# A change to a kernel

A Trainium2 kernel in raw Bass. Each change is traced through the code before it is run; then its result is given, and at the end why.

## The inputs

From the reference program:

~~~python
kernel_name = 'mk_adj_preln_d4_adj_r2_848ea0'
~~~

The reference program's inputs, by name, type and shape:

~~~text
x: float32 [64, 128, 384]
adj: float32 [64, 128, 128]
L0_gnn_Wq: float32 [384, 384]
L0_gnn_bq: float32 [384]
L0_gnn_Wk: float32 [384, 384]
L0_gnn_bk: float32 [384]
L0_gnn_Wv: float32 [384, 384]
L0_gnn_bv: float32 [384]
L0_gnn_beta: float32 []
L1_gnn_W_left: float32 [384, 384]
L1_gnn_b_left: float32 [384]
L1_gnn_W_self: float32 [384, 384]
L1_gnn_b_self: float32 [384]
L1_gnn_W_right: float32 [384, 384]
L1_gnn_b_right: float32 [384]
L1_gnn_gamma: float32 [384]
L1_gnn_beta: float32 [384]
L2_gnn_Wl: float32 [2, 384, 384]
L2_gnn_bl: float32 [2, 384]
L2_gnn_Ws: float32 [2, 384, 384]
L2_gnn_bs: float32 [2, 384]
L2_gnn_Wr: float32 [2, 384, 384]
L2_gnn_br: float32 [2, 384]
L2_gnn_ln_w: float32 [2, 384]
L2_gnn_ln_b: float32 [2, 384]
L3_gnn_Wq: float32 [384, 384]
L3_gnn_Wk: float32 [384, 384]
L3_gnn_Wv: float32 [384, 384]
L3_gnn_bv: float32 [384]
L3_gnn_Wo: float32 [384, 384]
L3_gnn_bo: float32 [384]
~~~

## The kernel

This version passes the check below. Parts that the changes do not touch are left out, as marked.

~~~python
from contextlib import ExitStack
import numpy as np
import concourse.bass as bass
from concourse import mybir
F32 = mybir.dt.float32
F16 = mybir.dt.float16
I32 = mybir.dt.int32
ALU = mybir.AluOpType
ACT = mybir.ActivationFunctionType
AX = mybir.AxisListType
G = 64
P = 128
D = 384
C = D // P
H = 12
HD = D // H
# ... lines 17 to 27 left out
class Turn:
    def __init__(self, eng, phase, t, values=None):
        self.eng, self.phase, self.t, self.values = eng, phase, t, values
# ... lines 31 to 39 left out
    def done(self, k=0, each=1, base=None):
        base = self.phase.base if base is None else base
# ... lines 42 to 54 left out
    def __init__(self, base=0, first=2, last=2, after=0):
        self.base, self.first, self.last, self.after = base, first, last, after
# ... lines 57 to 69 left out
class TwoLayerPhase(Phase):
# ... lines 71 to 79 left out
    def run(self, eng, step):
        for t in range(self.first):
            step(Turn(eng, self, t))
        with eng.Fori(self.first // 2 + 1, G - 1) as i:
            values = {"i": i}
            step(Turn(eng, self, (2, -1), values))
            step(Turn(eng, self, (2, 0), values))
        for t in range(self.tasks - self.last, self.tasks + self.after):
            step(Turn(eng, self, t))
def wait(eng, sem, value):
    if isinstance(value, int) and value <= 0:
        return
    eng.wait_ge(sem, value)
# ... lines 93 to 96 left out
def build(nc, ins, out):
    with ExitStack() as ctx:
        def sb(stack, name, shape, dt=F32):
            return stack.enter_context(nc.sbuf_tensor(name, shape, dt))
        semaphores = {}
        def sem(name):
            if name not in semaphores:
                semaphores[name] = ctx.enter_context(nc.semaphore(name))
            return semaphores[name]
        banks = [ctx.enter_context(nc.psum_tensor(f"bank{b}", [P, 512], F32)) for b in range(8)]
        x = sb(ctx, "x", [P, G, D])
        raw = sb(ctx, "raw_weights", [P, 6, C, D])
        raw_bias = sb(ctx, "raw_bias", [P, 10, D])
# ... lines 110 to 118 left out
        scale = sb(ctx, "weight_scale", [P, 4])
        unscale = sb(ctx, "weight_unscale", [P, 4])
        tables_ready = sem("tables_ready")
        weights_loaded = sem("weights_loaded")
        weights_asked = [0]
        w_chain, w_reduced, w_all_max, w_scaled = sem("w_chain"), sem("w_reduced"), sem("w_all_max"), sem("w_scaled")
        w_turned, w_hi_ready, w_lo_ready = sem("w_turned"), sem("w_hi"), sem("w_lo")
        w_bias, w_kept = sem("w_bias"), sem("w_kept")
        def wait_apart(eng, *awaited):
            eng.wait_ge(tables_ready, 1)
            for semaphore, value in awaited:
                wait(eng, semaphore, value)
        class Weights:
            count = {"phases": 0, "turned": 0, "split": 0, "chain": 0, "kept": 0, "bias": 0}
            def __init__(self, matrices, biases, groups, transposed):
                self.matrices, self.biases, self.groups, self.transposed = matrices, biases, groups, transposed
                self.group_of = {k: g for g, (ms, _) in enumerate(groups) for k in ms}
                self.work = [(k, c) for k in sorted(self.group_of) for c in range(C)]
                self.to_reduce = [(g, n, raw[:, k]) for g, (ms, _) in enumerate(groups) for n, k in enumerate(ms)]
                self.to_reduce += [(g, len(ms), raw_bias[:, bs[0]:bs[-1] + 1]) for g, (ms, bs) in enumerate(groups) if bs]
                self.to_load = [(raw[:, k], src.rearrange("(c p) n -> p c n", p=P)) for k, src in enumerate(matrices)]
                self.to_load += [(raw_bias[:, k] if src.shape[-1] > 1 else raw_bias[:, k, 0:1], src.partition_broadcast(P))
                                 for k, src in enumerate(biases)]
                self.begun = False
            def load(self, sp, number=None):
                for dst, src in self.to_load[:number]:
                    sp.dma_start(dst, src).then_inc(weights_loaded, 16)
                    weights_asked[0] += 16
                del self.to_load[:number]
                self.all_loaded = weights_asked[0]
            def link(self, dve, ins_):
                self.count["chain"] += 1
                ins_.then_inc(w_chain, 1)
                dve.wait_ge(w_chain, self.count["chain"])
            def largest(self, dve, number=None):
# ... lines 154 to 156 left out
                    dve.wait_ge(weights_loaded, self.all_loaded)
                last = None
                for g, n, src in self.to_reduce[:number]:
                    last = dve.tensor_reduce(amax[:, g, n:n + 1], src, AX.XY, ALU.max, apply_absolute_value=True)
                del self.to_reduce[:number]
                if last:
                    self.link(dve, last)
            def begin(self, w_hi, w_lo, keeps):
                self.w_hi, self.w_lo = w_hi, w_lo
                self.n_prepared, self.n_turned, self.n_split = (self.count[k] for k in ("phases", "turned", "split"))
                self.count["phases"] += 1
                self.count["split"] += len(self.work)
                self.count["turned"] += len(self.work) if self.transposed else 0
                self.count["kept"] += keeps
                self.bias_before = self.count["bias"]
                self.all_split, self.all_kept = self.count["split"], self.count["kept"]
            def ready(self, eng):
                eng.wait_ge(w_lo_ready, self.all_split)
                eng.wait_ge(w_kept, self.all_kept)
            def find_scales(self, dve):
                self.largest(dve)
                dve.tensor_reduce(gmax[:, :], amax[:, :, :], AX.X, ALU.max).then_inc(w_reduced, 1)
                dve.wait_ge(w_all_max, self.n_prepared + 1)
                self.link(dve, dve.tensor_scalar(pow2[:, :].bitcast(I32), gall[:, :].bitcast(I32), EXPONENT, None,
                                                 ALU.bitwise_and))
                self.link(dve, dve.tensor_scalar(pow2[:, :], pow2[:, :], 2.0 ** -60, None, ALU.max))
                self.link(dve, dve.reciprocal(scale[:, :], pow2[:, :]))
                dve.tensor_scalar(scale[:, :], scale[:, :], TOP, None, ALU.mult)
                dve.tensor_scalar(unscale[:, :], pow2[:, :], 1.0 / TOP, None, ALU.mult).then_inc(w_scaled, 1)
                dve.wait_ge(w_scaled, self.n_prepared + 1)
            def find_largest_of_all(self, pool):
                pool.wait_ge(w_reduced, self.n_prepared + 1)
                pool.partition_all_reduce(gall[:, :], gmax[:, :], P, bass.bass_isa.ReduceOp.max).then_inc(w_all_max, 1)
            def _source(self, n, k, c):
                return banks[n % 6][:, 0:D] if self.transposed else raw[:, k, c]
            def split_low(self, dve):
                for n, (k, c) in enumerate(self.work):
                    dve.wait_ge(w_hi_ready, self.n_split + n + 1)
                    g = self.group_of[k]
                    dve.scalar_tensor_tensor(out=self.w_lo[:, k, c], in0=self._source(n, k, c), scalar=scale[:, g:g + 1],
                                             in1=self.w_hi[:, k, c], op0=ALU.mult, op1=ALU.subtract).then_inc(w_lo_ready, 1)
            def split_high(self, act):
                act.wait_ge(w_scaled, self.n_prepared + 1)
                for n, (k, c) in enumerate(self.work):
# ... lines 201 to 203 left out
                    act.activation(self.w_hi[:, k, c], self._source(n, k, c), ACT.Copy,
                                   scale=scale[:, g:g + 1]).then_inc(w_hi_ready, 1)
            def turn(self, pe):
                pe.wait_ge(weights_loaded, self.all_loaded)
                for n, (k, c) in enumerate(self.work):
                    if n >= 6:
                        pe.wait_ge(w_lo_ready, self.n_split + n - 5)
                    for e in range(C):
                        mm = pe.transpose(banks[n % 6][:, c128(e)], raw[:, k, e, c128(c)], ident[:, :])
                    mm.then_inc(w_turned, 1)
            def bias_rows_high(self, act, rows, parts):
                act.wait_ge(w_scaled, self.n_prepared + 1)
                for n, biases, g in parts:
                    act.activation(rows[:, n:n + len(biases)], raw_bias[:, biases[0]:biases[-1] + 1], ACT.Copy,
                                   scale=scale[:, g:g + 1]).then_inc(w_bias, 1)
                    self.count["bias"] += 1
            def bias_rows_low(self, dve, rows, parts):
                dve.wait_ge(w_bias, self.bias_before + len(parts))
                for n, biases, g in parts:
                    low = rows[32:33, n:n + len(biases)]
                    dve.scalar_tensor_tensor(out=low, in0=raw_bias[32:33, biases[0]:biases[-1] + 1],
                                             scalar=scale[32:33, g:g + 1], in1=low, op0=ALU.mult,
                                             op1=ALU.subtract).then_inc(w_kept, 1)
        def make_tables(pool):
            made = sem("tables_made")
# ... lines 229 to 237 left out
            pool.affine_select(out=ident[:, :], in_=ident[:, :], compare_op=ALU.not_equal, fill=1.0,
                               base=0, pattern=[[-1, P]], channel_multiplier=1)
            pool.affine_select(out=beside[:, 0, :], in_=beside[:, 0, :], compare_op=ALU.is_gt, fill=0.0,
                               base=0, pattern=[[-1, P]], channel_multiplier=1)
            pool.affine_select(out=beside[:, 1, :], in_=beside[:, 1, :], compare_op=ALU.is_gt, fill=0.0,
                               base=0, pattern=[[1, P]], channel_multiplier=-1).then_inc(tables_ready, 1)
        def attention(tag, weights, last_layer, next_weights, extras, bias_rows=None, v_bias=None, minus_beta=None, out_bias=None):
            w_hi, w_lo = weights.w_hi, weights.w_lo
            with ExitStack() as s:
# ... lines 247 to 251 left out
                bias = sb(s, f"{tag}_minus_score_bias", [P, 2, P])
# ... lines 253 to 305 left out
                phase = Phase(G, first=4, after=2) if last_layer else Phase(0, last=4, after=2)
                def hTs(n_, k, c):
                    return hT[0][:, n_.slot(k), c128(c)], hT[1][:, n_.slot(k), c128(c)]
                with nc.Block() as block:
                    @block.sync
                    def _(sp):
# ... lines 312 to 319 left out
                        def write(n_, k):
                            before, ready = n_.done(k - 1, 16, base=0), n_.done(k, base=0)
                            wait_apart(sp, (out_written, before), (result_ready, ready))
                            sp.dma_start(out[n_.graph(k)], result[:, n_.slot(k), :]).then_inc(out_written, 16)
                        def step(n_):
# ... lines 325 to 335 left out
                            if next_weights and isinstance(n_.t, int) and n_.t < 2:
                                weights.ready(sp)
# ... lines 338 to 340 left out
                        phase.run(sp, step)
# ... lines 342 to 344 left out
                    def _(pool):
# ... lines 346 to 350 left out
                        def norm(n_, k):
# ... lines 352 to 355 left out
                            pool.tensor_tensor(ln[:, 1:2], ve[:, 1:2], ln[:, 0:1], ALU.mult).then_inc(ln_ready, 1)
                        def add_to_x(n_, k):
                            wait(pool, attended_ready, n_.done(k))
                            wait(pool, x_done, n_.done(k - 1))
                            pool.tensor_tensor(xsum[:, :], attended[:, :], v_bias[:, :], ALU.add).then_inc(xsum_ready, 1)
# ... lines 361 to 363 left out
                        def add_out_bias(n_, k):
                            wait_apart(pool, (result_ready, n_.done(k - 1, base=0)))
                            pool.tensor_tensor(xsum[:, :], x[:, n_.graph(k), :], out_bias[:, :], ALU.add).then_inc(xsum_ready, 1)
                        def fold_scores(n_):
                            wait(pool, max_ready[C - 1], n_.done())
                            wait(pool, quarter_ready, n_.done(-1, base=0))
                            pool.tensor_tensor(half[:, :, :], scores[:, :, 0:P // 2], scores[:, :, P // 2:P],
                                               ALU.add).then_inc(half_ready, 1)
                            wait(pool, half_ready, n_.done(base=0))
                            wait(pool, ssum_ready, n_.done(-1, base=0))
                            pool.tensor_tensor(quarter[:, :, :], half[:, :, 0:P // 4], half[:, :, P // 4:P // 2],
                                               ALU.add).then_inc(quarter_ready, 1)
                        def step(n_):
                            if isinstance(n_.t, int) and n_.t == 0:
# ... lines 378 to 383 stand in the diff
                            if n_.has(2):
                                norm(n_, 2)
                            if last_layer and n_.has(0):
                                fold_scores(n_)
                        phase.run(pool, step)
                    @block.scalar
                    def _(act):
                        act.preload_act_table(ACT.Exp)
                        act.wait_ge(tables_ready, 1)
                        def normed(n_, k):
                            wait_apart(act, (ln_ready, n_.done(k)), (hT_psum, n_.done(k - 1)))
                            act.activation(h[:, :], x[:, n_.graph(k), :], ACT.Relu, bias=ln[:, 1:2],
                                           scale=ln[:, 0:1]).then_inc(h_ready, 1)
# ... lines 397 to 400 left out
                        def exponents(n_, k, c):
                            wait(act, max_ready[c], n_.done(k))
                            wait(act, pT_psum[c], n_.done(k - 2))
                            for i in range(HC * c, HC * c + HC):
                                last = act.activation(probs[:, n_.slot(k), i, :], scores[:, i, :], ACT.Exp,
                                                      bias=nmax[:, n_.slot(k), i:i + 1], scale=-1.0)
                            last.then_inc(probs_ready[c], 1)
                        def q_split(n_, k):
                            wait(act, q_psum, n_.done(k))
                            act.activation(qT[0][:, :], q_bank[:, 0:D], ACT.Copy, scale=q_unscale[:, 0:1]).then_inc(q_hi, 1)
                        def k_split(n_, k):
                            wait(act, k_psum, n_.done(k))
                            act.activation(kT[0][:, :], k_bank[:, 0:D], ACT.Copy, scale=unscale[:, 1:2]).then_inc(k_hi, 1)
# ... lines 414 to 422 left out
                        def o_split(n_, k):
                            wait(act, oT_psum, n_.done(k, base=0))
# ... lines 425 to 459 left out
                    def _(dve):
# ... lines 461 to 503 left out
                        def score_sums(n_, k):
                            wait(dve, quarter_ready, n_.done(k, base=0))
                            dve.tensor_reduce(ssum[:, :], quarter[:, :, :], AX.X, ALU.add).then_inc(ssum_ready, 1)
                        def nonzero_sums(n_, k):
                            wait(dve, ssum_ready, n_.done(k, base=0))
                            dve.tensor_scalar(nonzero[:, :], ssum[:, :], 0.0, None, ALU.not_equal).then_inc(nonzero_ready, 1)
                        def kept_rows(n_, k):
                            wait(dve, nonzero_ready, n_.done(k, base=0))
                            dve.scalar_tensor_tensor(out=keep[:, n_.slot(k), :], in0=nmax[:, n_.slot(k), :], scalar=0.0,
                                                     in1=nonzero[:, :], op0=ALU.not_equal, op1=ALU.max).then_inc(keep_ready, 1)
                        def q_split(n_, k):
                            wait(dve, q_hi, n_.done(k))
                            dve.scalar_tensor_tensor(out=qT[1][:, :], in0=q_bank[:, 0:D], scalar=q_unscale[:, 0:1],
                                                     in1=qT[0][:, :], op0=ALU.mult, op1=ALU.subtract).then_inc(q_lo, 1)
                        def k_split(n_, k):
                            wait(dve, k_hi, n_.done(k))
                            dve.scalar_tensor_tensor(out=kT[1][:, :], in0=k_bank[:, 0:D], scalar=unscale[:, 1:2],
                                                     in1=kT[0][:, :], op0=ALU.mult, op1=ALU.subtract).then_inc(k_lo, 1)
                        def v_split(n_, k):
                            wait(dve, v_hi, n_.done(k))
                            dve.tensor_tensor(v[1][:, n_.slot(k), :, 0:HD], v_bank[:, 0:D].rearrange("p (h e) -> p h e", h=H),
                                              v[0][:, n_.slot(k), :, 0:HD], ALU.subtract).then_inc(v_lo, 1)
                        def p_split(n_, k, c):
                            wait(dve, pT_hi[c], n_.done(k))
                            hs = slice(HC * c, HC * c + HC)
                            dve.tensor_tensor(pT[1][:, hs, :], pT_banks[c][:, :].rearrange("p (h q) -> p h q", h=HC),
                                              pT[0][:, hs, :], ALU.subtract).then_inc(pT_lo[c], 1)
# ... lines 531 to 533 left out
                        def row_scales(n_, k):
                            wait(dve, rsum_ready, n_.done(k))
                            if last_layer:
                                wait(dve, keep_ready, n_.done(k, base=0))
                                dve.scalar_tensor_tensor(out=rnorm[:, :], in0=rsum[:, :], scalar=unscale[:, 2:3],
                                                         in1=keep[:, n_.slot(k), :], op0=ALU.mult, op1=ALU.mult).then_inc(rnorm_ready, 1)
                            else:
                                dve.tensor_scalar(rnorm[:, :], rsum[:, :], unscale[:, 2:3], None, ALU.mult).then_inc(rnorm_ready, 1)
                        def attend(n_, k):
                            wait(dve, rnorm_ready, n_.done(k))
                            wait(dve, oT_psum if last_layer else xsum_ready, n_.done(k - 1, base=0))
                            dve.tensor_tensor(attended[:, :].rearrange("p (h e) -> p h e", h=H), pv[:, :, 0:HD],
                                              rnorm[:, :].unsqueeze(2).to_broadcast([P, H, HD]), ALU.mult).then_inc(attended_ready, 1)
                        def o_split(n_, k):
                            wait(dve, oT_hi, n_.done(k, base=0))
                            dve.tensor_tensor(oT[1][:, :], oT_bank[:, 0:D], oT[0][:, :], ALU.subtract).then_inc(oT_lo, 1)
                        def add_result(n_, k):
                            wait(dve, o_psum, n_.done(k, base=0))
                            wait(dve, xsum_ready, n_.done(k))
                            wait(dve, out_written, n_.done(k - 2, 16, base=0))
                            dve.scalar_tensor_tensor(out=result[:, n_.slot(k), :], in0=o_bank[:, 0:D], scalar=unscale[:, 3:4],
                                                     in1=xsum[:, :], op0=ALU.mult, op1=ALU.add).then_inc(result_ready, 1)
                        def step(n_):
                            if isinstance(n_.t, int) and n_.t == 0:
                                for k in (0, 1):
                                    stats(n_, k)
                                    mean_var(n_, k)
                                    var_eps(n_, k)
                                turned_lo(n_, 0)
                                weights.find_scales(dve)
# ... lines 564 to 572 stand in the diff
                                k_split(n_, 0)
                            if n_.has(-2):
                                row_sums(n_, -2)
                            if n_.has(1):
# ... lines 577 to 606 left out
                            if last_layer and n_.has(-1):
                                kept_rows(n_, -1)
                            if last_layer and n_.has(-2):
                                add_result(n_, -2)
                            if n_.has(-1):
                                for c in range(C):
# ... lines 613 to 621 left out
                    def _(pe):
                        pe.wait_ge(tables_ready, 1)
                        def turn_h(n_, k):
                            wait(pe, hT_lo, n_.done(k - 1))
                            if last_layer:
                                wait(pe, result_ready, n_.done(k - 4, base=0))
# ... lines 628 to 631 left out
                        def project_turned(n_, k, w, bank, ready):
# ... lines 633 to 640 left out
                            mm.then_inc(ready, 1)
                        def project_v(n_, k):
                            wait(pe, v_lo, n_.done(k - 1))
                            if last_layer:
                                wait(pe, oT_lo, n_.done(k - 2, base=0))
                            for c in range(C):
                                mm = three_products(pe, v_bank[:, 0:D], hTs(n_, k, c), (w_hi[:, 2, c], w_lo[:, 2, c]),
                                                    first=c == 0, last=c == C - 1)
                            mm.then_inc(v_psum, 1)
                        def score(n_):
                            wait_apart(pe, (q_lo, n_.done()), (k_lo, n_.done()))
                            for m in range(C):
                                for a, b in ((0, 0), (0, 1), (1, 0)):
                                    for j in range(HC):
                                        rows = slice(HD * j, HD * j + HD)
                                        mm = pe.matmul(s_banks[j][:, c128(m)], qT[a][rows, c128(m)], kT[b][rows, c128(m)],
# ... lines 657 to 663 left out
                        def attend(n_, k):
                            wait(pe, v_lo, n_.done(k))
                            for c in range(C):
# ... lines 667 to 673 left out
                        def turn_o(n_, k):
                            wait(pe, attended_ready, n_.done(k))
                            wait(pe, v_lo, n_.done(k + 1 if n_.has(k + 1) else k))
                            for c in range(C):
                                mm = pe.transpose(oT_bank[:, c128(c)], attended[:, c128(c)], ident[:, :])
                            mm.then_inc(oT_psum, 1)
                        def project_out(n_, k):
                            wait(pe, oT_lo, n_.done(k, base=0))
                            if n_.has(k + 3):
                                wait(pe, hT_lo, n_.done(k + 3))
                            for c in range(C):
                                mm = three_products(pe, o_bank[:, 0:D], (oT[0][:, c128(c)], oT[1][:, c128(c)]),
                                                    (w_hi[:, 3, c], w_lo[:, 3, c]), first=c == 0, last=c == C - 1)
                            mm.then_inc(o_psum, 1)
                        def step(n_):
# ... lines 689 to 698 stand in the diff
                                project_turned(n_, 0, 1, k_bank, k_psum)
                            if n_.has(0):
                                score(n_)
# ... lines 702 to 709 left out
                            if n_.has(0):
                                wait(pe, max_ready[C - 1], n_.done())
                            if n_.has(-1):
                                for c in range(C):
# ... lines 714 to 723 left out
                        phase.run(pe, step)
# ... lines 725 to 732 left out
        def directed(tag, phase, graph_base, weights, extras, bias_rows, tables, next_weights):
            w_hi, w_lo = weights.w_hi, weights.w_lo
            with ExitStack() as s:
# ... lines 736 to 775 left out
                with nc.Block() as block:
                    @block.sync
                    def _(sp):
                        def step(n_):
# ... lines 780 to 783 left out
                            if isinstance(n_.t, int) and 1 <= n_.t < phase.first:
                                weights.ready(sp)
                                next_weights.load(sp, None if n_.t == phase.first - 1 else 2)
                        phase.run(sp, step)
                    @block.gpsimd
                    def _(pool):
                        pool.wait_ge(tables_ready, 1)
                        def norm(n_, k):
# ... lines 792 to 795 left out
                            pool.tensor_tensor(ln[:, 1:2], ve[:, 1:2], ln[:, 0:1], ALU.mult).then_inc(d["ln_ready"], 1)
                        def ctx_norm(n_, k):
# ... lines 798 to 801 left out
                            pool.tensor_tensor(cln[:, 1:2], cve[:, 1:2], cln[:, 0:1], ALU.mult).then_inc(d["cln_ready"], 1)
                        def sides_lo(n_):
                            wait(pool, d["a_hi"], n_.done())
                            pool.tensor_tensor(sidesv[1][:, :, :], sides[:, :, :], sidesv[0][:, :, :],
                                               ALU.subtract).then_inc(d["a_lo"], 1)
                        def right_lo(n_):
                            wait(pool, d["r_hi"], n_.done())
                            pool.tensor_tensor(rightv[1][:, :], right[:, :], rightv[0][:, :], ALU.subtract).then_inc(d["r_lo"], 1)
                        def gain(n_, k):
                            wait(pool, d["o_ready"], n_.done(k))
                            wait(pool, d["tail_ready"], n_.done(k - 1))
                            pool.tensor_tensor(og[:, :], o[:, :], tables[n_.kind(k)][0], ALU.mult).then_inc(d["gained"], 1)
# ... lines 814 to 819 left out
                                    wait(pool, d["x_done"], n_.graph_done(k - 1, graph_base))
                            pool.tensor_tensor(ob[:, :], og[:, :], tables[n_.kind(k)][1], ALU.add).then_inc(d["tail_ready"], 1)
                        def step(n_):
                            if isinstance(n_.t, int) and n_.t == 0:
# ... lines 824 to 829 stand in the diff
                            if n_.has(0):
                                sides_lo(n_)
                                right_lo(n_)
                            if n_.has(-1):
# ... lines 834 to 837 left out
                        phase.run(pool, step)
                    @block.scalar
                    def _(act):
                        act.preload_act_table(ACT.Exp)
                        act.wait_ge(tables_ready, 1)
                        def normed(n_, k):
                            wait_apart(act, (d["ln_ready"], n_.graph_done(k, graph_base)), (d["hT_psum"], n_.done(k - 1)))
                            act.activation(h[:, :], x[:, n_.graph(k), :], ACT.Relu, bias=ln[:, 1:2],
                                           scale=ln[:, 0:1]).then_inc(d["h_ready"], 1)
# ... lines 847 to 849 left out
                        def exponent(n_):
                            wait(act, d["nmax_ready"], n_.done())
                            wait(act, d["den_ready"], n_.done(-1))
                            act.activation(e[:, :], u_bank[:, 0:P], ACT.Exp, bias=nmax[:, 0:1], scale=scalev,
# ... lines 854 to 861 left out
                        def weighted_own(n_):
# ... lines 863 to 865 left out
                            act.activation(own[:, :], s_bank[:, 0:D], ACT.Copy, scale=diag[:, 0:1]).then_inc(d["own_ready"], 1)
                        def norm_ctx(n_, k):
                            wait(act, d["cln_ready"], n_.done(k))
                            wait(act, d["gained"], n_.done(k - 1))
                            act.activation(o[:, :], cx[:, :], ACT.Identity, bias=cln[:, 1:2],
                                           scale=cln[:, 0:1]).then_inc(d["o_ready"], 1)
# ... lines 872 to 902 left out
                    def _(dve):
# ... lines 904 to 909 left out
                        def var_eps(n_, k):
# ... lines 911 to 913 left out
                            dve.tensor_scalar(ve[:, 1:2], mv[:, 0:1], -1.0, None, ALU.mult).then_inc(d["var_ready"], 1)
                        def turned_lo(n_, k):
                            wait(dve, d["hT_hi"], n_.done(k))
                            dve.tensor_tensor(hT[1][:, n_.slot(k), :], hT_bank[:, 0:D], hT[0][:, n_.slot(k), :],
                                              ALU.subtract).then_inc(d["hT_lo"], 1)
                        def row_max(n_):
# ... lines 920 to 922 left out
                            dve.tensor_scalar(nmax[:, :], nraw[:, :], scalev, None, ALU.mult).then_inc(d["nmax_ready"], 1)
# ... lines 924 to 932 left out
                        def denominator(n_):
                            dve.scalar_tensor_tensor(out=den[:, :], in0=zsum[:, :], scalar=1e-10, in1=tsum[:, :],
                                                     op0=ALU.mult, op1=ALU.add).then_inc(d["den_ready"], 1)
                        def scaled_denominator(n_):
                            wait(dve, d["den_ready"], n_.done())
                            g = group[n_.kind()]
                            dve.tensor_scalar(scaled_den[:, :], den[:, :], scale[:, g:g + 1], None,
                                              ALU.mult).then_inc(d["scaled_den_ready"], 1)
                        def scaled_eps(n_):
                            wait(dve, d["scaled_den_ready"], n_.done())
                            dve.scalar_tensor_tensor(out=eps[:, :], in0=scaled_den[:, :], scalar=EPS_LN, in1=scaled_den[:, :],
                                                     op0=ALU.mult, op1=ALU.mult).then_inc(d["eps_ready"], 1)
                        def part_sides(n_):
                            wait(dve, d["a_lo"], n_.done(-1))
                            wait(dve, d["eT_psum"], n_.done())
                            dve.tensor_tensor(sides[:, :, :], e_bank[:, 0:P].unsqueeze(1).to_broadcast([P, 2, P]),
                                              beside[:, :, :], ALU.mult).then_inc(d["a_sum"], 1)
                        def left_lo(n_):
                            wait(dve, d["l_hi"], n_.done())
                            dve.tensor_tensor(leftv[1][:, :], left[:, :], leftv[0][:, :], ALU.subtract).then_inc(d["l_lo"], 1)
                        def biased(n_, psum_sem, sum_sem, lo_sem, full, bank, bias):
                            wait(dve, psum_sem, n_.done())
                            wait(dve, lo_sem, n_.done(-1))
                            dve.tensor_tensor(full[:, :], bank[:, 0:D], bias, ALU.add).then_inc(sum_sem, 1)
# ... lines 957 to 967 left out
                        def context_var_eps(n_, k):
# ... lines 969 to 972 left out
                            dve.tensor_scalar(cve[:, 1:2], cmv[:, 0:1], -1.0, None, ALU.mult).then_inc(d["cvar_ready"], 1)
# ... lines 974 to 978 left out
                        def step(n_):
                            stats_ahead = n_.has(2) and n_.kind(2) != "second"
                            if isinstance(n_.t, int) and n_.t == 0:
                                for k in (0, 1):
                                    stats(n_, k)
                                    mean_var(n_, k)
# ... lines 985 to 992 stand in the diff
                                row_max(n_)
                            if n_.has(-1):
                                context_stats(n_, -1)
# ... lines 996 to 1020 left out
                            if isinstance(n_.t, int) and n_.t >= phase.tasks - phase.last:
                                next_weights.largest(dve, 1 if n_.has(0) else 2)
                        phase.run(dve, step)
                    @block.tensor
                    def _(pe):
# ... lines 1026 to 1042 left out
                        def project(n_, part, bank, ready):
# ... lines 1044 to 1053 left out
                            mm.then_inc(ready, 1)
                        def step(n_):
                            if isinstance(n_.t, int) and n_.t == 0:
                                turn_h(n_, 0)
                                weights.turn(pe)
                                weights.ready(pe)
# ... lines 1060 to 1078 left out
                        phase.run(pe, step)
        def names(prefix, *rest):
            return [ins[f"{prefix}_gnn_{r}"] for r in rest]
        W0 = Weights(names("L0", "Wq", "Wk", "Wv"), names("L0", "bq", "bk", "bv", "beta"),
# ... lines 1083 to 1088 left out
        W3 = Weights(names("L3", "Wq", "Wk", "Wv", "Wo"), names("L3", "bv", "bo"), [([k], []) for k in range(4)], True)
        with ExitStack() as s:
            w_hi, w_lo = (sb(s, f"L0_w_{a}", [P, 3, C, D], F16) for a in ("hi", "lo"))
            bias_rows = sb(s, "L0_bias_rows", [P, 2, D], F16)
# ... lines 1093 to 1105 stand in the diff
        for tag, phase, base, weights, next_weights, kinds in (
                ("L1", Phase(0, first=4, last=6, after=2), 0, W1, W2, ("only",)),
                ("L2", TwoLayerPhase(G, first=3, last=3, after=2), G, W2, W3, ("first", "second"))):
            with ExitStack() as s:
                w_hi, w_lo = (sb(s, f"{tag}_w_{a}", [P, 3 * len(kinds), C, D], F16) for a in ("hi", "lo"))
                bias_rows = sb(s, f"{tag}_bias_rows", [P, len(kinds), D], F16)
                kept_rows = sb(s, f"{tag}_gain_offset_biases", [P, len(kinds), 4, D])
# ... lines 1113 to 1128 stand in the diff
            out_bias = sb(s, "L3_out_bias", [P, D])
# ... lines 1130 to 1139 stand in the diff
                    mm = three_products(pe, banks[6][:, 0:D], (bvT16[0][:, c, :], bvT16[1][:, c, :]),
# ... lines 1141 to 1155 stand in the diff
        "L2_gnn_ln_w", "L2_gnn_ln_b", "L3_gnn_Wq", "L3_gnn_Wk", "L3_gnn_Wv", "L3_gnn_bv", "L3_gnn_Wo", "L3_gnn_bo"]
def kernel(**inputs):
    import concourse.bacc as bacc
    from concourse.bass_utils import run_bass_kernel_spmd
# ... lines 1160 to 1171 left out
~~~

## The check

Each version is built for the chip and then run in the instruction-level simulator with its race detector on. The run must end, and the outputs must be finite and agree with the reference within bounds. A version can fail by a data race, a semaphore race, a deadlock, NaN or inf, wrong values, a read of memory that it has not written, or a refusal by the build. The simulator fills memory that was never written with NaN and refuses most reads of bytes that still belong to an earlier tile. The race detector takes semaphore waits and drains, with what follows from them, as order. Queue order serves between TensorE's matmuls and transposes, except in the row-tile case below; on another engine it does not order a compute instruction's write after an earlier compute instruction's read, whatever the distance. It also counts as data races, when nothing orders them, two engines on one PSUM bank and 32-partition quadrant, reads included; two matmuls from different row tiles of one tiling mode into one bank and quadrant; and two Pool instructions in which different Q7 cores both read or both write the same 16 partitions, the cores being counted from each operand's start partition. A wait on an engine's compute instruction covers its earlier compute instructions. Most reads of SBUF or PSUM bytes last written under another tensor's name are refused, padding included.

## Change 1, to the kernel above

~~~diff
--- before.py
+++ after.py
@@ -378,6 +378,8 @@
                                 norm(n_, 0)
                                 norm(n_, 1)
                                 weights.find_largest_of_all(pool)
+                                if "pool" in extras:
+                                    extras["pool"](pool)
                                 weights.ready(pool)
                             if n_.has(-2):
                                 (add_out_bias if last_layer else add_to_x)(n_, -2)
@@ -564,9 +566,12 @@
                                 dve.tensor_scalar(q_unscale[:, :], unscale[:, 0:1], -float((D if last_layer else HD) ** -0.5),
                                                   None, ALU.mult).then_inc(setup, 1)
                                 turned_lo(n_, 1)
+                                extras["dve_before"](dve)
                                 weights.split_low(dve)
                                 dve.wait_ge(setup, setups)
-                                extras["dve"](dve)
+                                if "dve_after" in extras:
+                                    extras["dve_after"](dve)
+                                weights.ready(dve)
                                 drop_masked(n_, 0)
                                 score_bias(n_, 0)
                                 q_split(n_, 0)
@@ -689,10 +694,12 @@
                             if isinstance(n_.t, int) and n_.t == 0:
                                 turn_h(n_, 0)
                                 turn_h(n_, 1)
+                                if "pe_before" in extras:
+                                    extras["pe_before"](pe)
                                 if weights.transposed:
                                     weights.turn(pe)
-                                if "pe" in extras:
-                                    extras["pe"](pe)
+                                if "pe_after" in extras:
+                                    extras["pe_after"](pe)
                                 weights.ready(pe)
                                 pe.wait_ge(setup, setups)
                                 project_turned(n_, 0, 0, q_bank, q_psum)
@@ -824,6 +831,7 @@
                                 norm(n_, 0)
                                 norm(n_, 1)
                                 weights.find_largest_of_all(pool)
+                                extras["pool"](pool)
                                 weights.ready(pool)
                             if n_.has(-1):
                                 ctx_norm(n_, -1)
@@ -985,8 +993,9 @@
                                     var_eps(n_, k)
                                 turned_lo(n_, 0)
                                 weights.find_scales(dve)
+                                extras["dve_before"](dve)
                                 weights.split_low(dve)
-                                extras["dve"](dve)
+                                weights.ready(dve)
                             if n_.has(-1):
                                 context(n_, -1)
                             if n_.has(0):
@@ -1093,13 +1102,13 @@
             v_bias = sb(s, "L0_bias_v", [P, D])
             minus_beta = sb(s, "L0_minus_beta", [P, 1])
             rows_of = [(0, [0], 0), (1, [1], 1)]
-            def keep_biases(dve):
-                W0.bias_rows_low(dve, bias_rows, rows_of)
-                dve.tensor_copy(v_bias[:, :], raw_bias[:, 2]).then_inc(w_kept, 1)
-                dve.tensor_scalar(minus_beta[:, :], raw_bias[:, 3, 0:1], -1.0, None, ALU.mult).then_inc(w_kept, 1)
-                dve.wait_ge(w_kept, W0.all_kept)
+            def keep_v_bias(pool):
+                pool.tensor_copy(v_bias[:, :], raw_bias[:, 2]).then_inc(w_kept, 1)
+                pool.tensor_scalar(minus_beta[:, :], raw_bias[:, 3, 0:1], -1.0, None, ALU.mult).then_inc(w_kept, 1)
             W0.begin(w_hi, w_lo, 4)
-            extras = {"dve": keep_biases, "act": lambda act: W0.bias_rows_high(act, bias_rows, rows_of)}
+            extras = {"act": lambda act: W0.bias_rows_high(act, bias_rows, rows_of),
+                      "dve_before": lambda dve: W0.bias_rows_low(dve, bias_rows, rows_of),
+                      "pool": keep_v_bias}
             attention("L0", W0, False, W1, extras, bias_rows=bias_rows, v_bias=v_bias, minus_beta=minus_beta)
         for name in d:
             d[name] = sem(f"dg_{name}")
@@ -1113,16 +1122,17 @@
                 rows_of = [(n, [5 * n + 1], n) for n in range(len(kinds))]
                 def bias_rows_high(act, weights=weights, rows=bias_rows, rows_of=rows_of):
                     weights.bias_rows_high(act, rows, rows_of)
-                def keep_biases(dve, weights=weights, rows=bias_rows, rows_of=rows_of, kept=kept_rows):
+                def bias_rows_low(dve, weights=weights, rows=bias_rows, rows_of=rows_of):
                     weights.bias_rows_low(dve, rows, rows_of)
-                    for n in range(len(rows_of)):
-                        dve.tensor_copy(kept[:, n, 0:2], raw_bias[:, 5 * n + 3:5 * n + 5]).then_inc(w_kept, 1)
+                def keep_rows(pool, number=len(kinds), kept=kept_rows):
+                    for n in range(number):
+                        pool.tensor_copy(kept[:, n, 0:2], raw_bias[:, 5 * n + 3:5 * n + 5]).then_inc(w_kept, 1)
                         for m, b in ((2, 0), (3, 2)):
-                            dve.tensor_scalar(kept[:, n, m], raw_bias[:, 5 * n + b], scale[:, n:n + 1], None,
-                                              ALU.mult).then_inc(w_kept, 1)
-                    dve.wait_ge(w_kept, weights.all_kept)
+                            pool.tensor_scalar(kept[:, n, m], raw_bias[:, 5 * n + b], scale[:, n:n + 1], None,
+                                               ALU.mult).then_inc(w_kept, 1)
                 weights.begin(w_hi, w_lo, 4 * len(kinds))
-                directed(tag, phase, base, weights, {"dve": keep_biases, "act": bias_rows_high}, bias_rows,
+                extras = {"act": bias_rows_high, "dve_before": bias_rows_low, "pool": keep_rows}
+                directed(tag, phase, base, weights, extras, bias_rows,
                          {kind: [kept_rows[:, n, m] for m in range(4)] for n, kind in enumerate(kinds)}, next_weights)
         with ExitStack() as s:
             w_hi, w_lo = (sb(s, f"L3_w_{a}", [P, 4, C, D], F16) for a in ("hi", "lo"))
@@ -1130,10 +1140,17 @@
             bvT16 = [sb(s, f"L3_bvT_{a}", [P, C, P], F16) for a in ("hi", "lo")]
             bv_turned, bv_split, bv_summed = sem("bv_turned"), sem("bv_split"), sem("bv_summed")
             W3.begin(w_hi, w_lo, 1)
-            def multiply_v_bias(pe):
+            def turn_v_bias(pe):
                 for c in range(C):
                     mm = pe.transpose(banks[6][:, c128(c)], raw_bias[:, 0, c128(c)], ident[:, :])
                 mm.then_inc(bv_turned, 1)
+            def split_v_bias(dve):
+                dve.wait_ge(bv_turned, 1)
+                turned_bv = banks[6][:, 0:D].rearrange("p (c q) -> p c q", c=C)
+                dve.tensor_copy(bvT16[0][:, :, :], turned_bv).then_inc(bv_split, 1)
+                dve.wait_ge(bv_split, 1)
+                dve.tensor_tensor(bvT16[1][:, :, :], turned_bv, bvT16[0][:, :, :], ALU.subtract).then_inc(bv_split, 1)
+            def multiply_v_bias(pe):
                 pe.wait_ge(bv_split, 2)
                 pe.wait_ge(w_lo_ready, W3.all_split)
                 for c in range(C):
@@ -1141,15 +1158,12 @@
                                         (w_hi[:, 3, c], w_lo[:, 3, c]), first=c == 0, last=c == C - 1)
                 mm.then_inc(bv_summed, 1)
             def keep_out_bias(dve):
-                dve.wait_ge(bv_turned, 1)
-                turned_bv = banks[6][:, 0:D].rearrange("p (c q) -> p c q", c=C)
-                dve.tensor_copy(bvT16[0][:, :, :], turned_bv).then_inc(bv_split, 1)
-                dve.wait_ge(bv_split, 1)
-                dve.tensor_tensor(bvT16[1][:, :, :], turned_bv, bvT16[0][:, :, :], ALU.subtract).then_inc(bv_split, 1)
                 dve.wait_ge(bv_summed, 1)
                 dve.scalar_tensor_tensor(out=out_bias[:, :], in0=banks[6][:, 0:D], scalar=unscale[:, 3:4],
                                          in1=raw_bias[:, 1], op0=ALU.mult, op1=ALU.add).then_inc(w_kept, 1)
-            attention("L3", W3, True, None, {"dve": keep_out_bias, "pe": multiply_v_bias}, out_bias=out_bias)
+            extras = {"pe_before": turn_v_bias, "dve_before": split_v_bias, "pe_after": multiply_v_bias,
+                      "dve_after": keep_out_bias}
+            attention("L3", W3, True, None, extras, out_bias=out_bias)
 _INS = ["x", "adj", "L0_gnn_Wq", "L0_gnn_bq", "L0_gnn_Wk", "L0_gnn_bk", "L0_gnn_Wv", "L0_gnn_bv", "L0_gnn_beta",
         "L1_gnn_W_left", "L1_gnn_b_left", "L1_gnn_W_self", "L1_gnn_b_self", "L1_gnn_W_right", "L1_gnn_b_right",
         "L1_gnn_gamma", "L1_gnn_beta", "L2_gnn_Wl", "L2_gnn_bl", "L2_gnn_Ws", "L2_gnn_bs", "L2_gnn_Wr", "L2_gnn_br",
~~~

### Trace

1. The hunks in order.
   - Attention Pool step: calls `extras["pool"](pool)` between `find_largest_of_all` and `weights.ready`, if present.
   - Attention DVE step: `dve_before` ahead of `split_low`, `dve_after` behind it, then `weights.ready(dve)` (`w_lo_ready`, `w_kept`).
   - Attention PE step: `pe_before` ahead of `turn`, `pe_after` behind it.
   - Directed Pool step: unconditional `extras["pool"](pool)` after `find_largest_of_all`.
   - Directed DVE step: `dve_before` ahead of `split_low`, then `ready`.
   - L0: `v_bias` and `minus_beta` now written by Pool; the bias rows stay on DVE.
   - L1/L2: `kept_rows` now written by Pool, reading `raw_bias` and `scale`.
   - L3: `keep_out_bias` cut in three; touches `banks[6]`, `bvT16`, `bv_turned`, `bv_split`, `bv_summed`, `out_bias`.

2. Count of `w_kept`. L0: `W0.begin(w_hi, w_lo, 4)`; `bias_rows_low` has two parts, so 2 on DVE, and `keep_v_bias` gives 2 on Pool: total 4. L1: one kind, 1 on DVE and 1 + 2 on Pool: 4, matching `4 * len(kinds)`. L2: 2 + 6 = 8. L3: 1 from `keep_out_bias`. The running totals are 4, 8, 16, 17. Can different increments meet a wait early? Each `ready` asks for the whole total of its phase, so every increment from both engines is needed. The count closes.

3. L0 on Pool. `pool.tensor_copy(v_bias[:, :], raw_bias[:, 2])` needs the bias DMA to have landed. Pool has just passed `pool.wait_ge(w_reduced, self.n_prepared + 1)`. DVE sends that increment from `find_scales`, after `largest` with its printed `dve.wait_ge(weights_loaded, self.all_loaded)`; the condition over that wait is left out. `raw_bias[:, 3, 0:1]` is the one column that the beta load fills. The operands are SBUF fp32 at partition 0, which Pool may use. Neither L0 instruction reads `scale`. Readers come after `ready`, on Pool as well as DVE, and SP calls `weights.ready(sp)` before it loads again. L0's Pool part closes.

4. L0 on DVE. `bias_rows_low` now precedes `split_low`. It waits `w_bias >= bias_before + 2`. ACT raises `w_bias` in `bias_rows_high`, which itself waits only for `w_scaled`, incremented by DVE in `find_scales` before this point. If the weights of L0 are not transposed, `split_high` before it on ACT needs nothing from `split_low`. Whether W0 is transposed is left out, as is ACT's call order.

5. L1 on Pool, t = 0. The printed order is `norm(n_, 0)`, `norm(n_, 1)`, `weights.find_largest_of_all(pool)`, `extras["pool"](pool)`, `weights.ready(pool)`. For L1, `n_prepared` is 1. Pool waits `w_reduced >= 2`, runs `partition_all_reduce(gall, gmax)` and raises `w_all_max` to 2 on completion. Then `keep_rows` runs with `number = 1`:
   - `pool.tensor_copy(kept[:, 0, 0:2], raw_bias[:, 3:5])`
   - `pool.tensor_scalar(kept[:, 0, 2], raw_bias[:, 0], scale[:, 0:1], None, ALU.mult)`
   - the same for `kept[:, 0, 3]` and `raw_bias[:, 2]`.
   There is no wait inside `keep_rows`, and none between it and `find_largest_of_all`.

6. Who writes `scale` for L1? In `find_scales`, DVE does `dve.wait_ge(w_all_max, self.n_prepared + 1)`, i.e. 2, and only then computes `pow2`, links, clamps, links, `dve.reciprocal(scale[:, :], pow2[:, :])`, links, `dve.tensor_scalar(scale[:, :], scale[:, :], TOP, ...)`, and increments `w_scaled` on the following `unscale` instruction. So both writes of `scale` start after the very increment that Pool's own reduction gives.
   Is there a path from those writes to Pool's reads? The signal would be `w_scaled >= 2`. ACT has it in `act.wait_ge(w_scaled, self.n_prepared + 1)`; Pool has no such wait in the printed code. The first later Pool wait on this chain is `weights.ready(pool)`, behind the reads.
   Is there a path the other way, from the reads to the writes? The writes await only `w_all_max`, raised by the reduction before the reads. Nothing orders them.

7. Was this order present before? The removed `keep_biases` ran on DVE after `find_scales`, which ends with `dve.wait_ge(w_scaled, self.n_prepared + 1)`. The move to Pool dropped the coverage of that wait. The Trainium skill's architecture overview says that engines run in parallel and are ordered only by semaphores, so the `scale` bytes are read by Pool and written by DVE with nothing between. `scale` is one persistent [P, 4] buffer holding L0's values, so no unwritten read arises: the values are finite but may be stale. The race is there on every schedule.

8. ACT order in directed. W1 is turned (`weights.turn(pe)` unconditionally), with 3 matrices by C = 3, so 9 pieces. At n = 6 PE waits `w_lo_ready >= n_split + 1`, from DVE's `split_low`, now behind `bias_rows_low`'s wait for `w_bias`. Would ACT be stuck in `split_high` ahead of `bias_rows_high`? If ACT runs `split_high` first, the cycle is closed; if `bias_rows_high` is first, it is not. ACT's calls are left out, so this stays open. Even in that case Pool and DVE meet `scale` earlier: DVE must finish `find_scales` before reaching `dve_before`, and Pool's reads depend on nothing in that cycle.

9. L2 has the same Pool reads with n = 0 and 1, columns 0 and 1 of `scale`: the same missing order.

10. L3. `turn_v_bias` reads `raw_bias[:, 0]` ahead of `turn`, whose `pe.wait_ge(weights_loaded, ...)` used to come first. W3's loads are issued during L2, and L2's DVE calls `next_weights.largest`; whether that and the end of the block bring PE the order rests on lines left out. The split itself chains: `bv_turned` 1, `bv_split` 1, 2, then PE waits `bv_split` 2 and all of `w_lo_ready`, then `bv_summed`, which DVE awaits before reading `banks[6]`. PE's transposes in `turn` use banks 0 to 5, so `banks[6]` is apart from them. No cycle: DVE's `split_low` no longer waits for anything after `turn`.

11. Weighing. The missing order on `scale` between DVE's `reciprocal`/`tensor_scalar` and Pool's `tensor_scalar` in `keep_rows` is certain from the printed lines and is met at the start of L1. The ACT cycle of step 8 is only possible and would come later; stale factors would also give wrong numbers, but behind the race. The forecast is a data race in SBUF.

Verdict before the run: it fails with a data race (chance of passing: 4 in 100).

### Result

The version failed with a data race.

~~~text
RaceCondition: Single-core race (core 0)
WRITE(weight_scale) without proper synchronization with prior op READ(weight_scale) which is Pool instruction #287, but this WRITE is only synchronized with Pool instructions through #283.
Prior Instruction I-2748 :  PL TensorScalarPtr out=[dt.float32@L1_gain_offset_biases_set+1152:[[1536, 128], [1, 384]]] in=[dt.float32@raw_bias_set+768:[[3840, 128], [1, 384]], dt.float32@weight_scale_set:[[4, 128], [1, 1]]] op0=AluOpType.mult reverse0=False op1=AluOpType.bypass reverse1=False apply_transpose=False is_tensor_scalar_addr=False is_scalar_tensor_tensor=False is_tensor_tensor_scan=False negate_second_output=False  update:S[w_kept]++1
Current Instruction I-3359 : DVE Reciprocal wait:S[w_chain]>=12 out=[dt.float32@weight_scale_set:[[4, 128], [1, 4]]] in=[dt.float32@pow2_set:[[4, 128], [1, 4]]]  update:S[w_chain]++1
~~~

## Trying a fix

Steps 5 and 6 found it: Pool #287 (I-2748, `m` = 3) reads `weight_scale`; DVE I-3359 `Reciprocal` writes it, ordered only through #283. `keep_rows` needs `w_scaled` before reading. Step 10's `turn_v_bias` likewise lost its `weights_loaded` wait; restore that too.

~~~diff
--- before.py
+++ after.py
@@ -1125,5 +1125,6 @@
                 def bias_rows_low(dve, weights=weights, rows=bias_rows, rows_of=rows_of):
                     weights.bias_rows_low(dve, rows, rows_of)
-                def keep_rows(pool, number=len(kinds), kept=kept_rows):
+                def keep_rows(pool, weights=weights, number=len(kinds), kept=kept_rows):
+                    pool.wait_ge(w_scaled, weights.n_prepared + 1)
                     for n in range(number):
                         pool.tensor_copy(kept[:, n, 0:2], raw_bias[:, 5 * n + 3:5 * n + 5]).then_inc(w_kept, 1)
@@ -1142,4 +1143,5 @@
             W3.begin(w_hi, w_lo, 1)
             def turn_v_bias(pe):
+                pe.wait_ge(weights_loaded, W3.all_loaded)
                 for c in range(C):
                     mm = pe.transpose(banks[6][:, c128(c)], raw_bias[:, 0, c128(c)], ident[:, :])
~~~

The `w_scaled` increment follows both writes of `scale` on DVE, so Pool's reads come after them in L1 and L2; `ready` on DVE holds the next rewrite behind those reads. DVE needs only the earlier reduction, so no new cycle arises. The PE wait repeats the one in `turn`. The risk left is hidden: ACT's left-out order of `split_high` and `bias_rows_high`, and earlier use of `banks[6]` in L3. Chance of passing: 76 in 100.

The patched version passed the check.

The pass confirms that the `w_scaled` wait cures the fault (it was not run on a chip). The wait also holds the `tensor_copy` calls, which do not read `scale`, so they get more order than they need. Pool keeps the work. No run tested the `weights_loaded` wait alone. Whether `turn_v_bias` needs it rests on left-out lines, so it may be more order than needed. Neither forecast doubt, ACT's order or `banks[6]`, failed the check.

## Why change 1 failed

The rule comes from the check: two engines' accesses to the same bytes are ordered only by semaphore waits or drains, with what follows from them. Before the change, `dve.wait_ge(w_scaled, self.n_prepared + 1)` at the end of `find_scales` protected the reads.

A chip could go wrong too: the Trainium skill's architecture page calls unsynchronized concurrent access to the same memory a real hazard. Stale factors would scale the kept biases wrongly.

The trace in hindsight. Steps 5 to 7 decided it, and step 9 rightly extended the fault to L2. Step 1 is wrong on L3: `keep_out_bias` is cut in two, into `split_v_bias` and `keep_out_bias`, and `multiply_v_bias` is cut in two as well, into `turn_v_bias` and `multiply_v_bias`. Step 10 finds no cycle, but its "no longer" misleads: in L3 `split_low` waited for nothing behind `turn` before the change either.

Step 8's possible cycle did not occur: the patched version leaves ACT's calls and DVE's order as they were, and its run ended. Step 4's doubt brought no failure either. Step 10 stays partly open: the patched version gives PE its own wait before it reads `raw_bias`, so the pass does not tell whether left-out lines already gave that order.

Step 2's count on `w_kept` holds, but it did not ask whether the next phase's increments could race with a wait. Both engines pass `ready` before they add those increments, so these come after the ones that the wait counted. The patched version still raises that one semaphore from DVE and Pool, and it passed without a semaphore race.

To carry over. When work moves to another engine, list each operand and the wait that covered it on the old engine. A value that another engine computes from the new engine's own earlier result may be read only after that engine's write, by a wait or drain or what follows from them.
